# A change to a kernel

A Trainium2 kernel in raw Bass. Each change is traced through the code before it is run; then its result is given, and at the end why.

## The inputs

From the reference program:

~~~python
kernel_name = 'mk_vit_tower_cls_d4_tok_img1024_r4_e944b1'
~~~

The reference program's inputs, by name, type and shape:

~~~text
x: float32 [8, 256, 256, 1]
cls_tok: float32 [1, 1, 256]
L0_tok_Wa: float32 [1024, 1]
L0_tok_ba: float32 [1]
L0_tok_Wd1: float32 [3072, 3]
L0_tok_bd1: float32 [3]
L0_tok_Wd2: float32 [12288, 3]
L0_tok_bd2: float32 [3]
L0_tok_Wd3: float32 [49152, 3]
L0_tok_bd3: float32 [3]
L0_attn_Wk: float32 [64, 256]
L0_attn_Wv: float32 [64, 256]
L0_attn_Wq: float32 [64, 256]
L0_attn_Wg: float32 [1, 256]
L0_attn_bg: float32 [1]
L0_attn_Wo: float32 [256, 64]
L0_ffn_norm_scale: float32 [256]
L0_ffn_w_router: float32 [8, 256]
L0_ffn_w_up: float32 [8, 1024, 256]
L0_ffn_w_down: float32 [8, 256, 512]
L1_attn_Wq_down: float32 [256, 1024]
L1_attn_Wk_down: float32 [256, 1024]
L1_attn_Wv_down: float32 [256, 1024]
L1_attn_Wq_up_c: float32 [64, 8]
L1_attn_Wq_up_e: float32 [64, 8]
L1_attn_Wk_up_c: float32 [64, 8]
L1_attn_Wk_up_e: float32 [64, 8]
L1_attn_Wv_up: float32 [64, 16]
L1_attn_Wc: float32 [256, 256]
L1_ffn_w_router: float32 [16, 256]
L1_ffn_gate_up_proj: float32 [16, 256, 1024]
L1_ffn_down_proj: float32 [16, 512, 256]
L1_ffn_w_gate: float32 [512, 256]
L1_ffn_w_up: float32 [512, 256]
L1_ffn_w_down: float32 [256, 512]
L2_attn_Win_f: float32 [1024, 256]
L2_attn_convw_f: float32 [512, 4]
L2_attn_convb_f: float32 [512]
L2_attn_Wx_f: float32 [80, 512]
L2_attn_Wdt_f: float32 [512, 16]
L2_attn_bdt_f: float32 [512]
L2_attn_Alog_f: float32 [512, 32]
L2_attn_Dp_f: float32 [512]
L2_attn_Wout_f: float32 [256, 512]
L2_attn_ln_g_f: float32 [256]
L2_attn_ln_b_f: float32 [256]
L2_attn_Win_b: float32 [1024, 256]
L2_attn_convw_b: float32 [512, 4]
L2_attn_convb_b: float32 [512]
L2_attn_Wx_b: float32 [80, 512]
L2_attn_Wdt_b: float32 [512, 16]
L2_attn_bdt_b: float32 [512]
L2_attn_Alog_b: float32 [512, 32]
L2_attn_Dp_b: float32 [512]
L2_attn_Wout_b: float32 [256, 512]
L2_attn_ln_g_b: float32 [256]
L2_attn_ln_b_b: float32 [256]
L2_attn_Wfuse: float32 [256, 512]
L2_attn_bfuse: float32 [256]
L2_ffn_gate_w: float32 [8, 256]
L2_ffn_down_w: float32 [8, 64, 256]
L2_ffn_down_b: float32 [8, 64]
L2_ffn_up_w: float32 [8, 256, 64]
L2_ffn_up_b: float32 [8, 256]
L3_attn_W_Q: float32 [256, 256]
L3_attn_W_K: float32 [256, 256]
L3_attn_W_V: float32 [256, 256]
L3_attn_W_K_prime: float32 [256, 256]
L3_attn_W_O: float32 [256, 256]
L3_attn_alpha: float32 []
L3_ffn_router_w: float32 [32, 256]
L3_ffn_router_b: float32 [32]
L3_ffn_weights1: float32 [32, 256, 64]
L3_ffn_bias1: float32 [32, 64]
L3_ffn_weights2: float32 [32, 64, 256]
L3_ffn_bias2: float32 [32, 256]
~~~

## The kernel

This version passes the check below. Parts that the changes do not touch are left out, as marked.

~~~python
from contextlib import ExitStack
import numpy as np
import concourse.bass as bass
from concourse import mybir
F32 = mybir.dt.float32
BF16 = mybir.dt.bfloat16
U32 = mybir.dt.uint32
ALU = mybir.AluOpType
ACT = mybir.ActivationFunctionType
AX = mybir.AxisListType.X
P = 128
B = 8
D = 256
C = D // P
IMG = 256
T = IMG + 1
TP = 3 * P
BANK = 512
NEG = -1.0e30
class Turn:
    def __init__(self, i, per, credit=0):
        self.i, self.per, self.credit = i, per, credit
    def __call__(self, n):
        return self.i * self.per + (n + self.credit)
def signal(nc, ctx, name):
    return ctx.enter_context(nc.semaphore(name))
class Link:
    def __init__(self, eng, sem):
        self.eng, self.sem, self.i, self.per, self.k, self.done = eng, sem, None, 0, 0, 0
    def __call__(self, ins):
        ins.then_inc(self.sem, 1)
        self.k += 1
        at = self.done + self.k
        self.eng.wait_ge(self.sem, at if self.i is None else self.i * self.per + at)
# ... lines 35 to 39 left out
def settle(eng, k):
    eng.sem_inc(k.passed, 1)
# ... lines 42 to 46 left out
def close_section(k, sems):
    if k.old is not None:
# ... lines 49 to 55 left out
def section_constants(nc, k, cls_tok):
    with nc.Block() as block:
# ... lines 58 to 60 left out
            sp.wait_ge(k.loads, 16)
        @block.vector
        def _(dve):
            nc.vector.memset(k.ones[:], 1.0)
# ... lines 65 to 71 stand in the diff
            pool.wait_ge(k.const_set, 1)
            nc.gpsimd.affine_select(out=k.ident[:], in_=k.ident[:], compare_op=ALU.not_equal, fill=1.0,
                                    base=0, pattern=[[-1, P]], channel_multiplier=1).then_inc(k.const_set, 1)
            pool.wait_ge(k.const_set, 2)
def section_tokens(nc, k, img, wa, wd, tok_b):
# ... lines 77 to 81 left out
    with ExitStack() as ctx:
        sb = lambda name, shape: ctx.enter_context(nc.sbuf_tensor("tok_" + name, shape, F32))
# ... lines 84 to 102 left out
        sigs = img_in, w_in, dots, summed, logits, exped, rec_done, out_done, tok_in = tuple(
            signal(nc, k.sems, "tok_" + n) for n in ("img_in", "w_in", "dots", "summed", "logits", "exped", "rec_done", "out_done", "tok_in"))
        with nc.Block() as block:
# ... lines 106 to 121 left out
            def _(pe):
                pe.wait_ge(dots, 1)
                nc.tensor.matmul(sums[:, 0:20], group[:], part[:], start=True, stop=True).then_inc(summed, 1)
# ... lines 125 to 129 left out
            def _(dve):
# ... lines 131 to 140 left out
                for l in (1, 2, 3):
                    R, N = cols[l], rows[l]
                    L, Hh = lo[:, :, 0:R, 0:2 * N], hi[:, :, 0:R, 0:2 * N]
# ... lines 144 to 157 left out
                for j, l in enumerate((3, 2, 1)):
                    n = 3 * cols[l] * rows[l]
                    for bb in range(BB):
                        for s in range(3):
                            at = j * 6 + bb * 3 + s
# ... lines 163 to 171 left out
                dve.wait_ge(summed, 1)
# ... lines 173 to 180 left out
                nc.vector.tensor_tensor(lg3, lg3, mx[:].unsqueeze(2).broadcast_to([P, 6, 3]), ALU.subtract).then_inc(logits, 1)
# ... lines 182 to 188 left out
                for bb in range(BB):
                    nc.vector.tensor_scalar_mul(low[3][:, bb], low[3][:, bb], ex[:, 18 + bb:19 + bb])
                    for j, l in enumerate((3, 2, 1)):
                        for s in range(3):
                            at = j * 6 + bb * 3 + s
                            last = nc.vector.tensor_scalar_mul(det[l][:, bb, s], det[l][:, bb, s], ex[:, at:at + 1])
                link(last)
                for l in (3, 2, 1):
                    R, N = cols[l], rows[l]
# ... lines 198 to 206 left out
                    for bb in range(BB):
                        L, Hh = lo[:, bb, 0:R, 0:2 * N], hi[:, bb, 0:R, 0:2 * N]
# ... lines 209 to 216 left out
def layer_norm(nc, k, block, first=0):
# ... lines 218 to 242 left out
    def scalar(act):
# ... lines 244 to 249 left out
        def root(i):
# ... lines 251 to 255 left out
            nc.scalar.activation(rstd[:], rstd[:], ACT.Exp, scale=-0.5).then_inc(k.ln_std, 1)
# ... lines 257 to 261 left out
    def vector(dve, use=None):
        def center(i):
            dve.wait_ge(k.ln_mean, i - first + 1)
            nc.vector.tensor_tensor(k.x[:, :, i, :], k.h[:, :, i, :], ps[:, 0, 0:T].unsqueeze(1).broadcast_to([P, C, T]), ALU.subtract).then_inc(k.ln_cent, 1)
        def normalize(i):
            dve.wait_ge(k.ln_std, i - first + 1)
            nc.vector.tensor_tensor(k.x[:, :, i, :], k.x[:, :, i, :], rstd[:].unsqueeze(1).broadcast_to([P, C, T]), ALU.mult).then_inc(k.ln_free, 1)
        dve.sem_inc(k.ln_free, 1 + first)
# ... lines 270 to 278 left out
def section_memory(nc, k, wqv, wk, wg, bg, wo):
# ... lines 280 to 284 left out
    with ExitStack() as ctx:
        sb = lambda name, shape: ctx.enter_context(nc.sbuf_tensor("mem_" + name, shape, F32))
        ps = lambda name, shape: ctx.enter_context(nc.psum_tensor("mem_" + name, shape, F32))
# ... lines 288 to 303 left out
        with nc.Block() as block:
# ... lines 305 to 319 left out
            def _(pe):
# ... lines 321 to 341 left out
                def spread(i):
                    if i == 0:
# ... lines 344 to 347 left out
                        ins.then_inc(s["turned"], 1)
                    else:
                        pe.wait_ge(s["cols"], i)
                    nc.tensor.matmul(p_c[:, 0:T], pick[:, i, :], cum[:], start=True, stop=True).then_inc(s["spread"], 1)
# ... lines 352 to 470 left out
NB, NE = 6, 4
# ... lines 472 to 516 left out
def section_lat(nc, k, con, fold, w_o, rope, normed):
    scale = 1.0 / DH ** 0.5
    SW = 3 * P
    open_section(nc, k, "lat")
    with ExitStack() as ctx:
        sb = lambda name, shape, dt=F32: ctx.enter_context(nc.sbuf_tensor("lat_" + name, shape, dt))
        ps = lambda name, shape: ctx.enter_context(nc.psum_tensor("lat_" + name, shape, F32))
# ... lines 524 to 546 left out
        free = [signal(nc, k.sems, "lat_free_" + n) for n in ("rows", "columns", "small0", "small1")]
# ... lines 548 to 564 left out
        with nc.Block() as block:
# ... lines 566 to 577 left out
            def _(pool):
# ... lines 579 to 588 left out
                def last_columns(u):
# ... lines 590 to 593 left out
                    hs = slice(J4 * group(u), J4 * group(u) + J4)
# ... lines 595 to 610 left out
            def _(pe):
                taken = [0]
                def take(*key):
                    n, slot, before = order[key]
# ... lines 615 to 656 left out
                def scores(u, jp):
# ... lines 658 to 665 left out
                    b1, b2 = (u + 2) % NB, u % NB
# ... lines 667 to 692 left out
                def values(u):
# ... lines 694 to 699 left out
                    for t in range(2):
                        for jp in (1, 0):
                            e = (2 * u + 1 - jp) % NE
                            for o in range(2):
                                j = 2 * jp + o
                                at = t * 544 + (J4 * group(u) + j) * 32
# ... lines 706 to 833 left out
            def _(dve):
# ... lines 835 to 863 left out
                def row_maxima(u, jp):
                    done(dve, "s1", u, jp)
                    src = bank("s1", u, jp)
                    js, at = slice(2 * jp, 2 * jp + 2), DH - DH * (u % 2)
# ... lines 868 to 997 left out
def section_duo(nc, k, con, w_q, w_k, w_k2, w_v, w_o, alpha):
    A, LR = 2, 64
    scale = 1.0 / DH ** 0.5
    open_section(nc, k, "duo")
    with ExitStack() as ctx:
        sb = lambda name, shape, dt=F32: ctx.enter_context(nc.sbuf_tensor("duo_" + name, shape, dt))
        ps = lambda name, shape: ctx.enter_context(nc.psum_tensor("duo_" + name, shape, F32))
# ... lines 1005 to 1027 left out
        free = [signal(nc, k.sems, "duo_free_" + n) for n in ("rows", "columns", "small0", "small1")]
# ... lines 1029 to 1046 left out
        with nc.Block() as block:
# ... lines 1048 to 1059 left out
            def _(pool):
# ... lines 1061 to 1073 left out
                def last_columns(u):
# ... lines 1075 to 1081 left out
                    hs = slice(J4 * group(u), J4 * group(u) + J4)
# ... lines 1083 to 1099 left out
            def _(pe):
                taken = [0]
                def take(*key):
                    n, slot, before = order[key]
# ... lines 1104 to 1139 left out
                def scores(u, a, jp):
# ... lines 1141 to 1148 left out
                    b1, b2 = (u + 2) % NB, u % NB
                    for t in range(2):
                        at = slice(t * 256, t * 256 + 256)
# ... lines 1152 to 1163 left out
                def last_key_columns(u):
                    i, g = u // G, u % G
                    hs = slice(J4 * group(u), J4 * group(u) + J4)
# ... lines 1167 to 1183 left out
                def last_key_values(u):
# ... lines 1185 to 1189 left out
                    for a in range(A):
                        at = slice(32 * a, 32 * a + 32)
                        nc.tensor.matmul(po[:, a, 0:256], vlb[at, i % 2, group(u)].rearrange("p j w -> p (j w)"), pl[at, u % 2, :], start=True, stop=False)
                def values(u, a):
# ... lines 1194 to 1197 left out
                    for t in range(2):
                        for jp in (1, 0):
                            e = (ua * 2 + 1 - jp) % NE
                            for o in range(2):
                                j = 2 * jp + o
                                at = t * 544 + (J4 * group(u) + j) * 32
# ... lines 1204 to 1278 left out
            def _(act):
# ... lines 1280 to 1318 left out
                def inverses(u):
                    act.wait_ge(s["log_in"], u + 1)
                    r = rc[:, u % 2].rearrange("p a t -> p (a t)")
                    nc.scalar.activation(r, r, ACT.Exp, scale=-1.0).then_inc(s["inv_in"], 1)
# ... lines 1323 to 1363 left out
            def _(dve):
# ... lines 1365 to 1389 left out
                def with_last_key(u):
# ... lines 1391 to 1395 left out
                    for a in range(A):
                        at = DH - DH * (u % 2) + a
# ... lines 1398 to 1400 left out
                    dve.sem_inc(s["mp_in"], 1)
# ... lines 1402 to 1422 left out
                def last_query_max(i):
                    done(dve, "lq", i)
                    link(nc.vector.tensor_reduce(mlq[:], bank("lq", i)[0:LR, 0:T], AX, ALU.max))
                    nc.vector.tensor_scalar(nlq[:, i % 2:i % 2 + 1], mlq[:], -scale, None, ALU.mult).then_inc(s["nlq_in"], 1)
# ... lines 1427 to 1481 left out
        close_section(k, [*s.values(), *free])
DI, NS_, RK, KC = 512, 32, 16, 4
DJ = DI // P
NQ_ = 8
QN = NS_ // NQ_
TU = T + KC - 1
def section_mamba(nc, k, con, dirs, bfuse, normed=0):
    UN = 2 * B
    L = T - 1
    open_section(nc, k, "mamba")
    with ExitStack() as ctx:
        sb = lambda name, shape, dt=F32: ctx.enter_context(nc.sbuf_tensor("ssm_" + name, shape, dt))
        ps = lambda name, shape: ctx.enter_context(nc.psum_tensor("ssm_" + name, shape, F32))
# ... lines 1495 to 1502 left out
        uc2, zs2, dt2, dtu2 = (sb(n, [P, 2, DJ, T]) for n in ("uc", "zs", "dt", "dtu"))
        part = sb("part", [NS_, 2, T], BF16)
        bst2 = sb("bst", [3 * NS_, 2, T], BF16)
        crow = sb("crow", [2 * NS_, 2, T])
# ... lines 1507 to 1512 stand in the diff
        da = sb("da", [P, 2, NQ_, L])
        hs = sb("hs", [P, 2, NQ_, L])
        hc = sb("hc", [P, 2, NQ_, L])
        bc_l = sb("bcl", [P, 2, 2, NS_])
        h_l = sb("hl", [P, 2, DJ, NS_])
        da_l, t_l = sb("dal", [P, DJ, NS_]), sb("tl", [P, DJ, NS_])
        y_l = sb("yl", [P, 2, DJ])
        e1, e2 = sb("e1", [P, DJ, T]), sb("e2", [P, DJ, T])
        pb = ps("pb", [P, 4, 2, L])
        py = ps("py", [P, 2, BANK])
# ... lines 1523 to 1542 stand in the diff
            return eyeb[:, n:n + 1].broadcast_to([3 * NS_, P])
        def units(eng, body):
            body(0, 0, 0, None, 0)
            with eng.Fori(0, B // 2 - 1) as m:
                body(2 * m + 1, 1, 0, 0, 0)
# ... lines 1548 to 1562 left out
        with nc.Block() as block:
            @block.sync
            def _(sp):
# ... lines 1566 to 1572 left out
                def store_c(u, v):
                    sp.wait_ge(s["crow_in"], u + 1)
                    sp.dma_start(c_dram[bass.ds(u, 1)].rearrange("o n t -> (o n) t"), crow[NS_:2 * NS_, v, :]).then_inc(s["c_out"], 16)
                def load_c(u, q):
                    if q == 0:
                        sp.wait_ge(s["c_out"], Turn(u, 16)(16))
                    sp.wait_ge(s["hc_done"], Turn(u, 2 * NCH, 16)(2 * DJ * (q - 1)))
                    sp.dma_start(cb[:, q % 2], c_dram[bass.ds(u, 1), q * NQ_:(q + 1) * NQ_, 0:L].rearrange("o n t -> (o n) t").partition_broadcast(P)).then_inc(s["c_odd" if q % 2 else "c_even"], 16)
# ... lines 1581 to 1601 left out
            def _(pool):
                pool.wait_ge(k.ln_free, B + 1)
                pool.sem_inc(s["hc_done"], 16)
                def lead(v):
                    nc.gpsimd.memset(e2[:, :, 0:3], 0.0)
                    nc.gpsimd.memset(dt2[:, v, :, 0:2], 0.0)
                    nc.gpsimd.memset(dtu2[:, v, :, 0:1], 0.0).then_inc(s["lead"], 1)
# ... lines 1609 to 1618 left out
                def cut_low(u, v, lo, hi, at):
                    w, js = hi - lo, slice(lo, hi)
                    link = soft_link(u, at)
                    if lo == 0:
                        pool.wait_ge(s["dt_exp"], u + 1)
                    link(nc.gpsimd.tensor_tensor(e1[:, js], e1[:, js], dtu2[:, v, js], ALU.mult), w)
                    nc.gpsimd.tensor_tensor(e1[:, js], e1[:, js], e2[:, js], ALU.subtract).then_inc(s["soft_low"], w)
                def soften(u, v, lo, hi, at):
                    w, js = hi - lo, slice(lo, hi)
                    link = soft_link(u, at)
# ... lines 1629 to 1632 left out
                    nc.gpsimd.tensor_tensor(dtu2[:, v, js], dt2[:, v, js], uc2[:, v, js], ALU.mult).then_inc(s["dt_set"], w)
                def soft_link(u, at):
                    n = [at]
# ... lines 1636 to 1640 left out
                def last_rate(u, v, d):
                    nc.gpsimd.tensor_tensor(da_l[:], a_n[:, d], dt2[:, v, :, L:T].broadcast_to([P, DJ, NS_]), ALU.mult).then_inc(s["rate_l"], 1)
                def last_token(u, v, d):
                    link = per_unit(pool, s["last_link"], u, 4)
                    nc.gpsimd.tensor_tensor(y_l[:, 1, :], uc2[:, v, :, L], cols[:, d, :, KC + 2], ALU.mult)
                    over_j = lambda ap: ap.unsqueeze(1).broadcast_to([P, DJ, NS_])
                    link(nc.gpsimd.tensor_tensor(t_l[:], dtu2[:, v, :, L:T].broadcast_to([P, DJ, NS_]), over_j(bc_l[:, v, 0]), ALU.mult))
# ... lines 1648 to 1652 left out
                def last_gate(u, v):
                    pool.wait_ge(s["y_last"], u + 1)
                    settle(pool, k)
                    nc.gpsimd.tensor_tensor(y_l[:, 0, :], y_l[:, 0, :], y_l[:, 1, :], ALU.add).then_inc(s["last_link"], 1)
                    pool.wait_ge(s["last_link"], u * 4 + 4)
# ... lines 1658 to 1671 stand in the diff
                            if (n, half) == (2, 1) and before is not None:
                                last_gate(u - 1, 1 - v)
                            if half:
                                nc.gpsimd.tensor_copy(h_l[:, v, j, q * NQ_:(q + 1) * NQ_], hs[:, n % 2, :, L - 1])
                            nc.gpsimd.tensor_tensor(hc[:, n % 2, part_], hs[:, n % 2, part_], cb[:, q % 2, part_, :], ALU.mult).then_inc(s["hc_done"], 1)
                        if n == 0 and before is not None:
                            last_token(u - 1, 1 - v, before)
                        if n == 10:
                            last_rate(u, v, d)
                        if after is not None:
                            if n == 0:
                                pool.wait_ge(s["dt_set"], Turn(u, DJ)(DJ))
# ... lines 1684 to 1709 left out
            def _(pe):
# ... lines 1711 to 1724 left out
                def time_step(u, j):
# ... lines 1726 to 1728 left out
                    if j >= 2:
                        pe.wait_ge(s["dt_free"], Turn(u, DJ)(j if j == 3 else 1))
                    nc.tensor.matmul(pm[:, int(j == 1), 0:T], w_dt[r, j * P:j * P + P], rank[r, :], start=True, stop=True).then_inc(s["dt_done"], 1)
                def turn_b(u, v):
                    pe.wait_ge(s["crow_in"], u + 1)
                    nc.tensor.matmul(pm[:, 0, 0:2 * NS_], crow[:, v, L:T].broadcast_to([2 * NS_, P]), k.ident[0:2 * NS_, 0:2 * NS_], start=True, stop=True)
                    for h in range(2):
                        ins = nc.tensor.transpose(pm[:, 0, (2 + h) * NS_:(3 + h) * NS_], crow[0:NS_, v, h * P:h * P + P], k.ident[0:NS_, 0:NS_])
                    ins.then_inc(s["last_bc"], 1)
                def turn_steps(u, v, h):
                    if h == 0:
                        pe.wait_ge(s["dt_set"], Turn(u, DJ)(DJ))
                        pe.wait_ge(s["last_out"], u + 1)
                    for j in range(DJ):
# ... lines 1743 to 1767 stand in the diff
                        pe.wait_ge(s["hc_done"], Turn(u, 2 * NCH, 16)(2 * n + m // 2 + 1))
                    if m == 0 and q == 0:
                        pe.wait_ge(s["ys_done"], Turn(u, DJ)((j | 1) + 1))
                        nc.tensor.matmul(sums(j), skip[:, d, j, :], uc2[:, v, j, 0:L], start=(j % 2 == 0), stop=False)
                    for o in range(2):
                        st = 2 * m + o
                        ins = nc.tensor.matmul(sums(j), k.ident[:], hc[:, n % 2, st, :], start=False, stop=(q == QN - 1 and st == NQ_ - 1 and j % 2 == 1))
                    if m == 3:
                        ins.then_inc(s["y_free"], 1)
                def outward(u, v, d, m):
                    if m == 0:
                        pe.wait_ge(s["ys_done"], Turn(u, DJ, DJ)(DJ))
# ... lines 1780 to 1783 left out
                    if m == 3:
                        ins.then_inc(s["o_done"], 1)
# ... lines 1786 to 1796 left out
                def body(u, v, d, before, after):
                    for n in range(NCH):
                        for m in range(4):
                            if 4 * n + m + 2 < SUB:
# ... lines 1801 to 1809 left out
                            if (n, m) == (1, 2):
                                pe.wait_ge(s["dtut_in"], Turn(u, 2)(2))
                                if (after, d) == (1, 0):
                                    pe.wait_ge(s["in_back"], 16 * 3)
                            if after is not None:
# ... lines 1815 to 1818 left out
                                if (n, m) in ((6, 1), (6, 2)):
                                    if m == 1 and before is not None:
                                        pe.wait_ge(s["o_out"], u)
# ... lines 1822 to 1830 left out
                                if (n, m) == (14, 0):
                                    pe.wait_ge(s["dt_free"], Turn(u + 1, DJ)(DJ))
# ... lines 1833 to 1835 left out
                            if before is not None:
# ... lines 1837 to 1840 left out
                                if (n, m) == (10, 1):
                                    if after is not None:
                                        pe.wait_ge(s["dt_free"], Turn(u + 1, DJ)(2))
# ... lines 1844 to 1846 left out
                                if (n, m) == (12, 2):
                                    if after is not None:
                                        pe.wait_ge(s["dt_free"], Turn(u + 1, DJ)(DJ))
# ... lines 1850 to 1859 left out
                pe.wait_ge(s["dt_free"], DJ)
# ... lines 1861 to 1878 left out
            def _(act):
# ... lines 1880 to 1882 left out
                act.sem_inc(s["proj_free"], 2)
                def take_u(u, v, d, n):
# ... lines 1885 to 1890 left out
                    nc.scalar.activation(e1[:, n, :], src, ACT.Identity, bias=cols[:, d, n, KC:KC + 1], scale=cols[:, d, n, KC - 1:KC]).then_inc(s["proj_free"], 1)
# ... lines 1892 to 1898 left out
                def take_rank(u, v):
                    act.wait_ge(s["xd_done"], u + 1)
                    nc.scalar.copy(crow[:, v, :], pm[0:2 * NS_, 0, 0:T]).then_inc(s["crow_in"], 1)
# ... lines 1902 to 1907 left out
                def stack(u, v):
                    act.wait_ge(s["part_cut"], 2 * u + 2)
                    for m, src in enumerate((part[:, 0], part[:, 1], rank)):
                        at = slice(m * NS_, m * NS_ + NS_)
                        ins = nc.scalar.copy(bst2[at, v, :], src[0:NS_, :])
                    ins.then_inc(s["stacked"], 1)
                def take_dt(u, v, d, j):
# ... lines 1915 to 1917 left out
                    nc.scalar.activation(e1[:, j, :], src, ACT.Abs, bias=cols[:, d, j, KC + 1:KC + 2]).then_inc(s["dt_free"], 1)
                def soften(u, v):
                    hlink = per_unit(act, s["act_head"], u, 2)
                    act.wait_ge(s["dt_free"], Turn(u, DJ)(DJ))
                    hlink(nc.scalar.activation(e1[:], e1[:], ACT.Exp, scale=-1.0))
                    nc.scalar.activation(dtu2[:, v], e1[:], ACT.Identity, bias=k.ones[:, 0:1], scale=-0.5)
                    hlink(nc.scalar.activation(e2[:], e1[:], ACT.Ln, bias=k.ones[:, 0:1]))
                    act.sem_inc(s["dt_exp"], 1)
# ... lines 1926 to 1928 left out
                def take_out(u):
                    act.wait_ge(s["o_done"], u + 1)
                    nc.scalar.copy(k.ln_cen[:], pm[:, :, 0:T]).then_inc(s["o_out"], 1)
                def square(u):
                    act.wait_ge(s["o_out"], u + 1)
                    nc.scalar.activation(k.ln_sq[:], k.ln_cen[:], ACT.Square).then_inc(s["sqd"], 1)
                def root(u):
                    act.wait_ge(s["var"], u + 1)
                    per_unit(act, s["act_tail"], u, 1)(nc.scalar.activation(k.ln_rstd[:], pm[:, 1, 0:T], ACT.Ln, bias=k.eps[:, 0:1]))
                    nc.scalar.activation(pm[:, 1, 0:T], k.ln_rstd[:], ACT.Exp, scale=-0.5).then_inc(s["std"], 1)
                def affine(u, d):
                    act.wait_ge(s["scaled"], u + 1)
                    for c in range(C):
                        ins = nc.scalar.activation(k.ln_cen[:, c, :], k.ln_cen[:, c, :], ACT.Identity, bias=lnc[:, d, 1, c:c + 1], scale=lnc[:, d, 0, c:c + 1])
                    ins.then_inc(s["normed"], 1)
                def decay(u, v, d, n, m, free):
                    q, j = n // DJ, n % DJ
# ... lines 1946 to 1952 stand in the diff
                    ins.then_inc(s["da_done"], 1)
                def take_last(u, v):
                    act.wait_ge(s["last_bc"], u + 1)
                    nc.scalar.copy(bc_l[:, v], pm[:, 0, 0:2 * NS_].rearrange("p (m n) -> p m n", m=2))
                    nc.scalar.copy(bt[:, v], pm[:, 0, 2 * NS_:4 * NS_].rearrange("p (h n) -> p h n", h=2)).then_inc(s["last_out"], 1)
                def take_steps(u):
# ... lines 1959 to 1975 stand in the diff
                def body(u, v, d, before, after):
                    for n in range(NCH):
                        if after is not None and n == 4:
                            take_u(u + 1, 1 - v, after, 2)
                        if n == 6 and before is not None:
                            take_out(u - 1)
                        if n == 8 and before is not None:
                            square(u - 1)
                        if n == 11 and before is not None:
                            root(u - 1)
                        if n == 12 and before is not None:
                            affine(u - 1, before)
# ... lines 1988 to 2007 stand in the diff
                            if n == 3:
                                take_u(u + 1, 1 - v, after, 1)
                            if n == 4:
                                take_u(u + 1, 1 - v, after, 3)
                            if n == 6:
                                take_z(u + 1, 1 - v, after)
                            if n == 8:
                                take_rank(u + 1, 1 - v)
                            if n == 9:
                                take_dt(u + 1, 1 - v, after, 0)
                                take_dt(u + 1, 1 - v, after, 1)
                                second(u + 1)
                            if n == 10:
                                take_dt(u + 1, 1 - v, after, 2)
                            if n == 11:
                                take_dt(u + 1, 1 - v, after, 3)
# ... lines 2024 to 2056 left out
            def _(dve):
# ... lines 2058 to 2060 left out
                link(nc.vector.memset(da[:, :, :, 0:1], 0.0))
# ... lines 2062 to 2064 left out
                nc.vector.tensor_copy(eyeb[:], eye3[:]).then_inc(s["eye_set"], 1)
                link(nc.vector.tensor_reduce(w_mid[:], w_out[:], AX, ALU.add))
                link(nc.vector.tensor_scalar_mul(w_mid[:], w_mid[:], 1.0 / D))
                nc.vector.tensor_tensor(w_out[:], w_out[:], w_mid[:].unsqueeze(3).broadcast_to([P, 2, DJ, D]), ALU.subtract).then_inc(s["w_ready"], 1)
                for dd in range(2):
# ... lines 2070 to 2076 stand in the diff
                def out_chunk(u, v, d, j):
                    dve.wait_ge(s["y_free"], Turn(u, NCH, 2)(NCH - DJ + (j | 1) + 1))
                    nc.vector.tensor_tensor(zs2[:, v, j, 0:L], zs2[:, v, j, 0:L], sums(j), ALU.mult).then_inc(s["ys_done"], 1)
                def out_last(u):
                    dve.wait_ge(s["sum_l"], u + 1)
                    nc.vector.tensor_reduce(y_l[:, 0, :], t_l[:], AX, ALU.add).then_inc(s["y_last"], 1)
                def scale(u):
                    dve.wait_ge(s["std"], u + 1)
                    nc.vector.tensor_tensor(k.ln_cen[:], k.ln_cen[:], pm[:, 1, 0:T].unsqueeze(1).broadcast_to([P, C, T]), ALU.mult).then_inc(s["scaled"], 1)
                def add(u, d):
                    dve.wait_ge(s["f_done"], u + 1)
                    for c in range(C):
                        hb = k.h[:, c, bass.ds(image(u, d), 1), :].rearrange("p o t -> p (o t)")
                        if d == 0:
                            ins = nc.vector.scalar_tensor_tensor(out=hb, in0=pm[:, c, 0:T], scalar=lnc[:, 0, 2, c:c + 1], in1=hb, op0=ALU.add, op1=ALU.add)
# ... lines 2092 to 2122 stand in the diff
                                if (n, m) == (2, 0):
                                    out_last(u - 1)
                                if (n, m) == (11, 2):
                                    scale(u - 1)
                                if (n, m) == (13, 1):
                                    add(u - 1, before)
                product(0, 0, 0)
# ... lines 2130 to 2134 left out
                scale(last)
                add(last, 1)
        close_section(k, s.values())
def section_adapters(nc, k, w_g, w_d, b_d, w_u, b_u):
# ... lines 2139 to 2141 left out
    with ExitStack() as ctx:
        sb = lambda name, shape, dt=F32: ctx.enter_context(nc.sbuf_tensor("ada_" + name, shape, dt))
        ps = lambda name, shape: ctx.enter_context(nc.psum_tensor("ada_" + name, shape, F32))
# ... lines 2145 to 2149 left out
        st = sb("st", [B, 4])
# ... lines 2151 to 2158 left out
        py = k.ln_ps
        s = {n: signal(nc, k.sems, "ada_" + n) for n in "w_in pooled logits sm_in sm_out diag_set spread gates_set h_done h_act h_scaled y_done y_out".split()}
        ln_tensor, ln_scalar, ln_vector = layer_norm(nc, k, None)
        with nc.Block() as block:
# ... lines 2163 to 2168 left out
            def _(pe):
                def down(i, half):
                    if i:
                        pe.wait_ge(s["h_act"], 2 * i + half - 1)
# ... lines 2173 to 2194 left out
                nc.tensor.matmul(pl[:, 0:B * E], k.ones[0:B, 0:P], diag[:].rearrange("p b e -> p (b e)"), start=True, stop=True).then_inc(s["spread"], 1)
# ... lines 2196 to 2216 left out
            def _(dve):
# ... lines 2218 to 2222 left out
                def scale(i):
# ... lines 2224 to 2236 left out
                nc.vector.tensor_scalar(lg[:], pl[0:B, 0:E], st[:, 0:1], None, ALU.subtract).then_inc(s["sm_in"], 1)
# ... lines 2238 to 2253 left out
                nc.vector.tensor_tensor(diag[:], wt[:].unsqueeze(1).broadcast_to([B, B, E]), k.ident[0:B, 0:B].unsqueeze(2).broadcast_to([B, B, E]), ALU.mult).then_inc(s["diag_set"], 1)
                dve.wait_ge(s["spread"], 1)
# ... lines 2256 to 2271 left out
NCK = -(-NTOK // P)
# ... lines 2273 to 2275 left out
NCK = -(-NTOK // P)
def chunk_width(m):
    return min(P, NTOK - m * P)
def section_sparse(nc, k, tag, E, top, w_router, w_up, w_down, b_router=None, scale=None, shared=False, ahead=0):
# ... lines 2280 to 2291 left out
    with ExitStack() as ctx:
        sb = lambda name, shape, dt=F32: ctx.enter_context(nc.sbuf_tensor(tag + "_" + name, shape, dt))
        ps = lambda name, shape: ctx.enter_context(nc.psum_tensor(tag + "_" + name, shape, F32))
# ... lines 2295 to 2310 left out
        mx, st, gt = sb("mx", [P, 2, NCK]), sb("st", [P, NCK]), sb("gt", [P, 3, NCK])
# ... lines 2312 to 2364 left out
        with nc.Block() as block:
            @block.sync
            def _(sp):
# ... lines 2368 to 2370 left out
                if rms:
                    sp.dma_start(sc[:], scale).then_inc(s["r_in"], 16)
# ... lines 2373 to 2430 left out
            def _(pe):
# ... lines 2432 to 2444 left out
                def turn_and_route(i):
                    if i == 0:
                        pe.wait_ge(s["rw_set"], 1)
                    for m in chunks_of[i]:
                        w = chunk_width(m)
                        at = slice(m * P, m * P + w)
# ... lines 2451 to 2579 left out
            def _(act):
# ... lines 2581 to 2596 left out
                def take_tokens(i):
                    for m in chunks_of[i]:
                        w = chunk_width(m)
                        act.wait_ge(s["turned"], m + 1)
# ... lines 2601 to 2613 left out
                def scale_tokens(chunks):
                    act.wait_ge(s["gate_set"], 1)
                    act.wait_ge(s["tok_out"], NCK)
                    for m in chunks:
                        w = chunk_width(m)
                        nc.scalar.activation(tok[0:w, m, rows], tok[0:w, m, rows], ACT.Copy, scale=gt[0:w, 0, m:m + 1]).then_inc(s["tok_set"], 1)
                if top != "sigmoid1":
                    act.wait_ge(s["tok_out"], NCK)
                    act.sem_inc(s["tok_set"], NCK)
# ... lines 2623 to 2652 left out
                def take_result(b):
# ... lines 2654 to 2656 left out
                    nc.scalar.activation(yo[:, b % YR, :], pl[:, 1, 0:D], ACT.Copy if glu else ACT.Relu).then_inc(s["y_in"], 1)
# ... lines 2658 to 2674 left out
            def _(dve):
# ... lines 2676 to 2686 left out
                def center(i):
                    dve.wait_ge(s["mean"], i + 1)
                    nc.vector.tensor_tensor(k.x[:, :, i % B, :], k.h[:, :, i % B, :], pu[:, i % 2, 0, 0:T].unsqueeze(1).broadcast_to([P, C, T]), ALU.subtract).then_inc(s["cent"], 1)
                def normalize(i):
                    dve.wait_ge(s["std"], i + 1)
                    xb = k.x[:, :, i % B, :]
                    by = lambda g: rstd[:, i % 2, g].unsqueeze(1).broadcast_to([P, C, T])
                    if rms and i < B:
                        if i >= 2:
                            dve.wait_ge(s["skipped"], i - 1)
                        nc.vector.tensor_tensor(xn[:, i % 2], xb, by(0), ALU.mult).then_inc(s["xn_set"], 1)
# ... lines 2698 to 2702 left out
                    ins.then_inc(s["free"], 1)
# ... lines 2704 to 2878 left out
                if ahead:
                    dve.wait_ge(s["free"], B + ahead)
        close_section(k, [*s.values(), *wsem, *gsem])
def build(nc, a, out, last):
    with ExitStack() as ctx:
        sb = lambda name, shape, dt=F32: ctx.enter_context(nc.sbuf_tensor(name, shape, dt))
        k = Kit()
        k.const_set, k.loads, k.stored, k.passed = [signal(nc, ctx, name) for name in ("const_set", "loads", "stored", "passed")]
# ... lines 2887 to 2899 stand in the diff
        section_constants(nc, k, a["cls"])
        section_tokens(nc, k, a["img"], a["wa"], [None, a["wd3"], a["wd2"], a["wd1"]], a["tok_b"])
        if last >= 1:
            section_memory(nc, k, a["mem_wqv"], a["mem_wk"], a["mem_wg"], a["mem_bg"], a["mem_wo"])
        if last >= 2:
            section_sparse(nc, k, "moe0", 8, "softmax2", a["moe0_r"], a["moe0_up"], a["moe0_down"], scale=a["moe0_scale"], ahead=B - 2)
# ... lines 2906 to 2958 left out
def layouts(i):
# ... lines 2960 to 2986 left out
    two = lambda w: np.concatenate([np.concatenate([w, np.zeros_like(w)], axis=1), np.concatenate([np.zeros_like(w), w], axis=1)])
# ... lines 2988 to 3033 left out
~~~

## The check

Each version is built for the chip and then run in the instruction-level simulator with its race detector on. The run must end, and the outputs must be finite and agree with the reference within bounds. A version can fail by a data race, a semaphore race, a deadlock, NaN or inf, wrong values, a read of memory that it has not written, or a refusal by the build. The simulator fills memory that was never written with NaN and refuses most reads of bytes that still belong to an earlier tile. The race detector takes semaphore waits and drains, with what follows from them, as order. Queue order serves between TensorE's matmuls and transposes, except in the row-tile case below; on another engine it does not order a compute instruction's write after an earlier compute instruction's read, whatever the distance. It also counts as data races, when nothing orders them, two engines on one PSUM bank and 32-partition quadrant, reads included; two matmuls from different row tiles of one tiling mode into one bank and quadrant; and two Pool instructions in which different Q7 cores both read or both write the same 16 partitions, the cores being counted from each operand's start partition. A wait on an engine's compute instruction covers its earlier compute instructions. Most reads of SBUF or PSUM bytes last written under another tensor's name are refused, padding included.

## Change 1, to the kernel above

~~~diff
--- before.py
+++ after.py
@@ -65,7 +65,6 @@
             nc.vector.memset(k.mean[:], 1.0 / D)
             nc.vector.memset(k.eps[:, 0:1], 1e-5)
             nc.vector.memset(k.eps[:, 1:2], 1e-6)
-            nc.vector.memset(k.xb[:], 0.0)
             nc.vector.memset(k.ident[:], 0.0).then_inc(k.const_set, 1)
         @block.gpsimd
         def _(pool):
@@ -1507,6 +1506,7 @@
         bt = sb("bt", [P, 2, 2, NS_])
         dtut = sb("dtut", [P, 2, DI])
         tp = sb("tp", [P, 2, 2, 2, DI])
+        bs = sb("bs", [P, 2, 4, L])
         rank = sb("rank", [2 * NS_ + RK, T])
         cb = sb("cb", [P, 2, NQ_, L])
         eyeb = sb("eyeb", [3 * NS_, NS_], BF16)
@@ -1523,20 +1523,20 @@
         pm = k.ln_ps
         c_dram = nc.dram_tensor("ssm_c_dram", [UN, NS_, T], F32).ap()
         names = ("w_first w_in w_ready eye_set rates in_back out_back proj_done proj_free lead uc_done xd_done xd_out part_set part_cut stacked last_bc last_out rate_l decay_l sum_l y_last z_last dt_done "
-                 "dt_free dt_exp dt_set crow_in c_out c_even c_odd dtut_done dtut_in tp_in b_done b_free da_done b_set hc_done y_free ys_done o_done o_out "
+                 "dt_free dt_exp dt_set crow_in c_out c_even c_odd dtut_done dtut_in tp_in b_done scanned da_done b_set hc_done y_free ys_done o_done o_out "
                  "sqd var std scaled normed f_done f_out conv_link soft_link soft_low soft_top last_link act_head act_tail").split()
         s = {n: signal(nc, k.sems, "ssm_" + n) for n in names}
         ln_tensor, ln_scalar, ln_vector = layer_norm(nc, k, None, normed)
         NCH = DJ * QN
         SUB = 4 * NCH
-        TM = 3
-        TURNED = (1, 2, 3)
+        PAIRS = SUB // 2
+        TURNED = (1, 3)
         def sums(j):
             return py[:, j // 2, j % 2 * L:j % 2 * L + L]
-        def turned(p):
-            return p % 4 == TM and p // 4 // DJ in TURNED
-        def made(p):
-            return sum(not turned(i) for i in range(p + 1))
+        def turned(r):
+            return r % 2 == 1 and r // 2 // DJ in TURNED
+        def made(r):
+            return sum(not turned(i) for i in range(r + 1))
         def image(u, d):
             return u - B * d
         def one_state(n):
@@ -1658,14 +1658,14 @@
                     settle(pool, k)
                     nc.gpsimd.tensor_tensor(zs2[:, v, :, L], zs2[:, v, :, L], y_l[:, 0, :], ALU.mult).then_inc(s["z_last"], 1)
                 def body(u, v, d, before, after):
-                    scanned, summed = Turn(u, SUB, 4), Turn(u, NCH, 2)
+                    scanned, summed = Turn(u, PAIRS), Turn(u, NCH, 2)
                     for n in range(NCH):
                         q, j = n // DJ, n % DJ
                         if j == 0:
                             pool.wait_ge(s["c_odd" if q % 2 else "c_even"], Turn(u, 32)(16 * (q // 2 + 1)))
                         for half in range(2):
                             part_ = slice(4 * half, 4 * half + 4)
-                            pool.wait_ge(s["b_free"], scanned(4 * n + 2 * half + 2))
+                            pool.wait_ge(s["scanned"], scanned(2 * n + half + 1))
                             if half == 0:
                                 pool.wait_ge(s["y_free"], summed(n - 1))
                             settle(pool, k)
@@ -1743,25 +1743,36 @@
                         ins = nc.tensor.transpose(pm[:, h, j * P:j * P + P], dtu2[:, v, j, h * P:h * P + P], k.ident[:])
                     ins.then_inc(s["dtut_done"], 1)
                 def turn_products(u, v, p):
-                    q, j = p // 4 // DJ, p // 4 % DJ
+                    q, j, i = p // 4 // DJ, p // 4 % DJ, p % 2
                     if j == 0:
-                        pe.wait_ge(s["tp_in"], Turn(u, len(TURNED))(TURNED.index(q) + 1))
-                    pe.wait_ge(s["b_free"], Turn(u, SUB, 4)(p - 3))
+                        pe.wait_ge(s["tp_in"], Turn(u, 2 * len(TURNED))(2 * TURNED.index(q) + i + 1))
                     for o in range(2):
                         for h in range(2):
-                            ins = nc.tensor.transpose(pb[:, p % 4, o, h * P:h * P + P], tp[:, TURNED.index(q) % 2, o, h, j * P:j * P + P], k.ident[:])
-                    ins.then_inc(s["b_done"], 1)
+                            ins = nc.tensor.transpose(pb[:, p % 4, o, h * P:h * P + P], tp[:, i, o, h, j * P:j * P + P], k.ident[:])
+                    if i:
+                        ins.then_inc(s["b_done"], 1)
+                def bank_free(u, r):
+                    if r < 2:
+                        if not (isinstance(u, int) and u == 0):
+                            pe.wait_ge(*((s["scanned"], Turn(u, PAIRS)(0)) if r else (s["b_set"], Turn(u, made(PAIRS - 1))(0))))
+                    elif turned(r - 2):
+                        pe.wait_ge(s["scanned"], Turn(u, PAIRS)(r - 1))
+                    else:
+                        pe.wait_ge(s["b_set"], Turn(u, made(PAIRS - 1))(made(r - 2)))
                 def spread_b(u, v, p):
-                    if turned(p):
+                    r = p // 2
+                    if p % 2 == 0:
+                        bank_free(u, r)
+                    if turned(r):
                         turn_products(u, v, p)
                         return
                     if p == 0:
                         pe.wait_ge(s["stacked"], u + 1)
-                    pe.wait_ge(s["b_free"], Turn(u, SUB, 4)(p - 3))
                     for o in range(2):
                         st = p // 4 // DJ * NQ_ + 2 * (p % 4) + o
                         ins = nc.tensor.matmul(pb[:, p % 4, o, :], one_state(st), bst2[:, v, 0:L], start=True, stop=True)
-                    ins.then_inc(s["b_done"], 1)
+                    if p % 2:
+                        ins.then_inc(s["b_done"], 1)
                 def total(u, v, d, n, m):
                     q, j = n // DJ, n % DJ
                     if m % 2 == 0:
@@ -1946,7 +1957,7 @@
                     if q == 0 and m == 0:
                         act.wait_ge(s["dt_set"], Turn(u, DJ)(j + 1))
                     if free is not None:
-                        act.wait_ge(s["b_free"], free)
+                        act.wait_ge(s["scanned"], free)
                     for o in range(2):
                         st = q * NQ_ + 2 * m + o
                         ins = nc.scalar.activation(da[:, n % 2, 2 * m + o, 1:L], dt2[:, v, j, 1:L], ACT.Exp, scale=a_n[:, d, j, st:st + 1])
@@ -1959,17 +1970,17 @@
                     for h in range(2):
                         act.wait_ge(s["dtut_done"], Turn(u, 2)(h + 1))
                         nc.scalar.copy(dtut[:, h, :], pm[:, h, :]).then_inc(s["dtut_in"], 1)
-                def products(u, v, q, o, free):
-                    if o == 0:
+                def products(u, v, q, i, free):
+                    if i == 0:
                         act.wait_ge(s["last_out"], u + 1)
                         act.wait_ge(s["dtut_in"], Turn(u, 2)(2))
                         if free is not None:
                             act.wait_ge(s["b_done"], free)
-                    st = q * NQ_ + 2 * TM + o
-                    for h in range(2):
-                        ins = nc.scalar.activation(tp[:, TURNED.index(q) % 2, o, h, :], dtut[:, h, :], ACT.Copy, scale=bt[:, v, h, st:st + 1])
-                    if o:
-                        ins.then_inc(s["tp_in"], 1)
+                    for o in range(2):
+                        st = q * NQ_ + 4 + 2 * i + o
+                        for h in range(2):
+                            ins = nc.scalar.activation(tp[:, i, o, h, :], dtut[:, h, :], ACT.Copy, scale=bt[:, v, h, st:st + 1])
+                    ins.then_inc(s["tp_in"], 1)
                 def decay_last(u):
                     act.wait_ge(s["rate_l"], u + 1)
                     nc.scalar.activation(da_l[:], da_l[:], ACT.Exp).then_inc(s["decay_l"], 1)
@@ -1988,20 +1999,17 @@
                         if n == 15:
                             decay_last(u)
                         for m in range(4):
-                            free = Turn(u, SUB, 4)(4 * (n - 1) + m + 1) if n or before is not None else None
+                            free = Turn(u, PAIRS)(2 * (n - 1) + m // 2 + 1) if n or before is not None else None
                             if n + 1 < NCH:
                                 decay(u, v, d, n + 1, m, free)
                             elif after is not None:
                                 decay(u + 1, 1 - v, after, 0, m, free)
                         if n == 0:
                             take_steps(u)
-                        if n == 1:
-                            for o in range(2):
-                                products(u, v, 1, o, Turn(u, SUB)(0) if before is not None else None)
-                        if n in (5, 7):
-                            products(u, v, 2, n // 2 - 2, Turn(u, SUB)(0) if before is not None else None)
-                        if n in (9, 10):
-                            products(u, v, 3, n - 9, Turn(u, SUB)(32))
+                        if n in (1, 2):
+                            products(u, v, 1, n - 1, Turn(u, PAIRS)(0) if before is not None else None)
+                        if n in (8, 10):
+                            products(u, v, 3, n // 2 - 4, Turn(u, PAIRS)(PAIRS // 2))
                         if after is not None:
                             if n == 2:
                                 take_u(u + 1, 1 - v, after, 0)
@@ -2070,7 +2078,6 @@
                     for j in range(DJ):
                         ins = nc.vector.tensor_scalar(skip[:, dd, j, :], k.ident[:], cols[:, dd, j, KC + 2:KC + 3], None, ALU.mult)
                 ins.then_inc(s["w_ready"], 1)
-                dve.sem_inc(s["b_free"], 4)
                 dve.sem_inc(s["y_free"], 2)
                 dve.sem_inc(s["ys_done"], DJ)
                 dve.sem_inc(s["f_out"], 2)
@@ -2092,31 +2099,38 @@
                         else:
                             ins = nc.vector.tensor_tensor(hb, hb, pm[:, c, T - 1::-1], ALU.add)
                     ins.then_inc(s["f_out"], 1)
-                def product(u, v, p):
-                    j = p // 4 % DJ
-                    if p < 4 * DJ and p % 4 == 0:
+                def product(u, v, r):
+                    j, at = r // 2 % DJ, 2 * (r % 2)
+                    if r < 2 * DJ and r % 2 == 0:
                         dve.wait_ge(s["dt_set"], Turn(u, DJ)(j + 1))
-                    b2 = pb[:, p % 4]
-                    dve.wait_ge(s["b_done"], Turn(u, SUB)(p + 1))
-                    nc.vector.tensor_tensor(b2, b2, dtu2[:, v, j:j + 1, 0:L].broadcast_to([P, 2, L]), ALU.mult).then_inc(s["b_set"], 1)
+                    dve.wait_ge(s["b_done"], Turn(u, PAIRS)(r + 1))
+                    if r >= 2 or not (isinstance(u, int) and u == 0):
+                        dve.wait_ge(s["scanned"], Turn(u, PAIRS)(r - 1))
+                    spread = pb[:, at:at + 2].rearrange("p g s t -> p (g s) t")
+                    nc.vector.tensor_tensor(bs[:, r % 2], spread, dtu2[:, v, j:j + 1, 0:L].broadcast_to([P, 4, L]), ALU.mult).then_inc(s["b_set"], 1)
+                def scan(u, r):
+                    n, half = r // 2, r % 2
+                    if half == 0:
+                        dve.wait_ge(s["hc_done"], Turn(u, 2 * NCH, 16)(2 * n - 2))
+                    dve.wait_ge(s["da_done"], Turn(u, SUB)(2 * r + 2))
+                    if turned(r):
+                        dve.wait_ge(s["b_done"], Turn(u, PAIRS)(r + 1))
+                        steps = pb[:, 2:4].rearrange("p g s t -> p (g s t)")
+                    else:
+                        dve.wait_ge(s["b_set"], Turn(u, made(PAIRS - 1))(made(r)))
+                        steps = bs[:, half].rearrange("p s t -> p (s t)")
+                    four = lambda ap: ap[:, n % 2, 4 * half:4 * half + 4, :].rearrange("p s t -> p (s t)")
+                    nc.vector.tensor_tensor_scan(four(hs), four(da), steps, 0.0, ALU.mult, ALU.add).then_inc(s["scanned"], 1)
                 def body(u, v, d, before, after):
-                    for n in range(NCH):
-                        for m in range(4):
-                            p = 4 * n + m
-                            if p + 1 < SUB:
-                                if not turned(p + 1):
-                                    product(u, v, p + 1)
-                            elif after is not None:
-                                product(u + 1, 1 - v, 0)
-                            if m == 0:
-                                dve.wait_ge(s["hc_done"], Turn(u, 2 * NCH, 16)(2 * n - 2))
-                            dve.wait_ge(s["da_done"], Turn(u, SUB)(p + 1))
-                            if turned(p):
-                                dve.wait_ge(s["b_done"], Turn(u, SUB)(p + 1))
-                            else:
-                                dve.wait_ge(s["b_set"], Turn(u, made(SUB - 1))(made(p)))
-                            two = lambda ap: ap.rearrange("p s t -> p (s t)")
-                            nc.vector.tensor_tensor_scan(two(hs[:, n % 2, 2 * m:2 * m + 2, :]), two(da[:, n % 2, 2 * m:2 * m + 2, :]), two(pb[:, p % 4]), 0.0, ALU.mult, ALU.add).then_inc(s["b_free"], 1)
+                    for r in range(PAIRS):
+                        n = r // 2
+                        if r + 1 < PAIRS:
+                            if not turned(r + 1):
+                                product(u, v, r + 1)
+                        elif after is not None:
+                            product(u + 1, 1 - v, 0)
+                        scan(u, r)
+                        for m in (2 * (r % 2), 2 * (r % 2) + 1):
                             if before is not None:
                                 if n in (0, 2) and m in (1, 2):
                                     out_chunk(u - 1, 1 - v, before, n + m - 1)
@@ -2887,13 +2901,11 @@
         k.old, k.stale = None, []
         k.h = sb("h", [P, C, B, T])
         k.x = sb("x", [P, C, B, T])
-        k.xb = sb("xb", [P, C, TP])
         k.cls = sb("cls", [P, C])
         k.ones = sb("ones", [P, TP])
         k.mean = sb("mean", [P, P])
         k.ident = sb("ident", [P, P])
         k.eps = sb("eps", [P, 2])
-        k.junk = sb("junk", [P, P])
         k.ln_cen, k.ln_sq, k.ln_rstd = sb("ln_cen", [P, C, T]), sb("ln_sq", [P, C, T]), sb("ln_rstd", [P, T])
         k.ln_ps = ctx.enter_context(nc.psum_tensor("ln_ps", [P, 2, BANK], F32))
         k.iota, k.tri, k.ctx = a["iota"], a["tri"], ctx
~~~

### Trace

1. The hunks in order:
- Constants: the memset of `k.xb` goes.
- Mamba buffers: new `bs`, [P, 2, 4, 256] fp32 in SBUF.
- Names: `b_free` becomes `scanned`. `PAIRS` = 32, `TURNED` = (1, 3), and `turned` and `made` go by pair r.
- Pool body: `scanned` waits per pair.
- PE: `turn_products`, new `bank_free`, and `spread_b`; these touch the four `pb` banks, `tp`, `b_done`, `b_set`, `tp_in`.
- ACT: `decay` waits on `scanned`; `products` is re-indexed by i; the schedule in `body` changes.
- DVE: the credit of 4 on `b_free` goes; `product` writes `bs` instead of `pb`; `scan` covers four states; the loop runs over pairs.
- build: `k.xb` and `k.junk` go.

2. Constants of the section: DJ = 4, QN = 4, NCH = 16, SUB = 64, PAIRS = 32. Pair r is chunk n = r//2 and half r%2. Even pairs use `pb` banks 0 and 1, odd pairs banks 2 and 3, since [2, 256] fp32 is 2 KiB. `turned(r)` holds for odd r with n//4 in (1, 3): r = 9, 11, 13, 15, 25, 27, 29, 31. So `made(31)` = 24, which matches the products issued per unit.

3. Space: `bs` takes 8192 bytes per partition; `xb` (3072) and `junk` (512) are given back, a net growth of 4608 in this section. Several weight buffers stand in left-out lines, so the total cannot be formed. Whether a left-out line still names `k.xb` or `k.junk` does not show; no printed one does.

4. Operands. `product` reads `pb[:, at:at+2]` as [P, 4, 256] across two banks, with one SBUF tensor. `scan` on a turned pair reads 1024 contiguous fp32 of PSUM with `da` from SBUF. The Trainium skill allows VectorE one PSUM tensor input and states that trn2 may read several banks in one instruction. Otherwise `da` and `bs` both start at partition 0. The four states merge legally: `da[:, :, :, 0:1]` is zero, so the recurrence restarts at each state.

5. Is `b_done` counted right? `spread_b` increments at `if p % 2`, `turn_products` at `if i`, with i = p % 2. That is once per pair, 32 a unit. `product` and a turned `scan` wait for u*32 + r + 1. For r = 9 (p = 18, 19) the count is 10. It covers both banks, because matmuls complete in order.

6. Is a bank rewritten too early? `bank_free` runs at the even p of each pair.
- r = 2 waits `b_set` >= u*24 + made(0) = 1: product 0 has read banks 0 and 1.
- r = 11 follows r = 9, which is turned, and waits `scanned` >= u*32 + 10, so pairs 0 to 9 are scanned.
- r = 0 of a later unit waits `b_set` >= u*24: product 30 of the unit before is done.
- r = 1 waits `scanned` >= u*32: pair 31, turned, is scanned.

Only unit 0 skips, by `isinstance(u, int) and u == 0`; unit 1 as an int 1 does not. DVE and PE therefore never hold the same bank together.

7. `bs[:, r % 2]`: the write by product r follows the read by scan r-2, on the same engine, where queue order is not enough. The wait is `scanned` >= u*32 + r - 1, which covers pairs 0 to r-2. For `product(u+1, ..., 0)` it is (u+1)*32 - 1, pair 30, already issued. No self-deadlock: product r+1 asks for pairs up to r-1 while scan r is next. The read waits `b_set` >= u*24 + made(r), and all 1024 columns were written under `bs`.

8. `da`: `scan` waits `da_done` >= u*64 + 2r + 2, both sub-blocks. `decay` for chunk n+1, sub m waits pair 2(n-1) + m//2. At n = 0 that gives u*32 - 1 and u*32, pairs 30 and 31 of the unit before, which used slot 1 as chunk 1 does. At n = 15, chunk 0 of the next unit waits chunk 14. Closed.

9. `hs`: `scan` at half 0 waits `hc_done` for 2n - 2 halves, chunks up to n-2, and that covers half 1. Pool waits `scanned` >= u*32 + 2n + half + 1, so its copy at L-1 in half 1 sees all eight states.

10. `tp`: `products` fills `tp[:, i]` with states q*8 + 4 + 2i + o; the reader has p%4 = 2 + i and the same i. Increments are four a unit, in the order (1,0), (1,1), (3,0), (3,1), and PE waits u*4 + 2*index + i + 1. Reuse: q = 3 at n = 8 waits `b_done` >= u*32 + 16, pair 15, the last of q = 1. The next unit waits u*32, pair 31. Only i = 0 waits, and i = 1 follows it on ACT. Chunk 4 is spread from PE step 16 with `products` at n = 1, 2; chunk 12 from step 48 with n = 8, 10. ACT stays ahead.

11. Does the coarser DVE order close a cycle with PE? Product r+1 stands before scan r and needs p = 2r + 3. PE spreads two subs ahead, so that comes at step 2r + 1. `total` at m even waits `hc_done` of its pair. If `total` ran at its own step, step 2r would wait for scan r while step 2r + 1 was still to come. The lines that call `total` are left out.

12. Printed lines bound that lag. `total` at n = 0 waits for `ys_done` from `out_chunk` 1, issued by DVE at (0, 2). In the passing kernel that stands behind the product for p = 3, spread at PE step 1, so `total` cannot have run at step 0: it lags. The new (0, 2) comes after product 2, spread at step 3, so a lag of at least three subs is needed. At n = 2 `out_chunk` 3 comes after product 6, spread at step 11, again three. `out_chunk` 2 and 3 are placed at n = 2 and wait for all 16 totals of the unit before, which suits a lag of a chunk. Such a lag of four rules out the cycle; the exact number does not show.

13. Later waits: `scale` at (11, 2) now follows product 24, spread at step 47. `scaled` is taken by `affine` at ACT n = 12, and the printed PE waits on that tail start at (12, 2), step 50. `add` at (13, 1) follows product 26 and scan 26, with no product 27 before it, as pair 27 is turned. No cycle.

14. `scanned` and `b_set` rise only on DVE, `b_done` on PE, `tp_in` on ACT, so no wait can be met by a different engine's increment. Values stay fp32 through `bs`.

15. Weighing: the riskiest new access is the rewrite of `bs` and of the `pb` pairs, closed by `scanned` >= u*32 + r - 1 and by `bank_free`. What remains is the unseen lag of `total` (a possible deadlock) and the unseen space total. No printed line fails; the forecast is a pass.

Verdict before the run: it passes the check (chance of passing: 77 in 100).

### Result

The version passed the check. It also gave the right result on a Trainium2 chip.

## Why change 1 passed

A near version failed with a data race:

~~~text
RaceCondition: Single-core race (core 0)
WRITE(ssm_bs) without proper synchronization with prior op READ(ssm_bs) which is DVE instruction #1009, but this WRITE is only synchronized with DVE instructions through #1007.
Prior Instruction I-21776 : DVE TensorScalarPtr wait:S[ssm_b_set]>=1 out=[dt.float32@ssm_hs_set:[[4096, 128], [1, 1024]]] in=[dt.float32@ssm_da_set:[[4096, 128], [1, 1024]], 0, dt.float32@ssm_bs_set:[[2048, 128], [1, 1024]]] op0=AluOpType.mult reverse0=False op1=AluOpType.add reverse1=False apply_transpose=False is_tensor_scalar_addr=False is_scalar_tensor_tensor=True is_tensor_tensor_scan=True negate_second_output=False  update:S[ssm_scanned]++1
[cut]
~~~

From that version to this one:

~~~diff
--- before.py
+++ after.py
@@ -2105,4 +2105,6 @@
                         dve.wait_ge(s["dt_set"], Turn(u, DJ)(j + 1))
                     dve.wait_ge(s["b_done"], Turn(u, PAIRS)(r + 1))
+                    if r >= 2 or not (isinstance(u, int) and u == 0):
+                        dve.wait_ge(s["scanned"], Turn(u, PAIRS)(r - 1))
                     spread = pb[:, at:at + 2].rearrange("p g s t -> p (g s) t")
                     nc.vector.tensor_tensor(bs[:, r % 2], spread, dtu2[:, v, j:j + 1, 0:L].broadcast_to([P, 4, L]), ALU.mult).then_inc(s["b_set"], 1)
~~~

The riskiest place is the new buffer `bs`. It has two halves, `bs[:, r % 2]`, so product r overwrites what scan r-2 reads, and both run on DVE. The check's rule decides it: outside TensorE, queue order does not order a compute instruction's write after an earlier compute instruction's read.

The near version lacks only the two lines ending in `dve.wait_ge(s["scanned"], Turn(u, PAIRS)(r - 1))`. Its message names a read of `ssm_bs` by a scan waiting `S[ssm_b_set]>=1`, instruction #1009, and says that the write is ordered only through #1007. The first trips are product 0, product 1, scan 0, product 2, so the pair is likely scan 0 and product 2. `bank_free` for r = 2 waits only for `made(0)` = 1 on `b_set`, so `b_done` carries product 0 to DVE and says nothing of scan 0.

In this version product 2 waits `scanned` >= 1, which is scan 0. `product(u + 1, 1 - v, 0)` waits (u+1)*32 - 1, through pair 30, already issued, so DVE does not block itself. `bank_free` holds each `pb` pair until its last reader has finished. The near version on a chip: not run.

The trace in hindsight. The forecast was right. Step 7 decided it: it named the write by product r after the read by scan r-2, said queue order is not enough on DVE, and closed it with `scanned` >= u*32 + r - 1, the very wait the near version lacks. Two statements are loose, and neither touches the verdict. In step 10, steps 16 and 48 are where the turned subs 18 and 50 are spread; with the spread two subs ahead, chunks 4 and 12 themselves start at steps 14 and 46. In step 13, the PE wait printed at (12, 2) is on `dt_free`, not on anything that follows `scaled`, so no printed PE wait on that tail supports it. Recounted: 24 products a unit, 4608 bytes of growth, `bank_free` counts 1 and 10, `tp` reuse at 16, and product 24 spread at step 47 all hold. Steps 3, 11, 12 and 13 rested on left-out lines; the lag of four in step 12 was a guess, and so was the start of the tail in step 13. The pass settles that the build has the space and that no deadlock arises, though the exact lag of `total` still does not show.

To carry over. When an in-place PSUM product is moved to a two-slot SBUF buffer written and read on the same VectorE queue, check that each rewrite waits on a completion count covering the read two trips earlier, and that this count is already issued ahead of the wait.
